# A change to a kernel

A Trainium2 kernel in Tile for eight cores. Each change is traced through the code before it is run; then its result is given, and at the end why.

## The reference

~~~python
import numpy as np
import jax
import jax.numpy as jnp
def _softmax(x, axis=-1):
    return jax.nn.softmax(x, axis=axis)
def _gelu(x):
    return jax.nn.gelu(x, approximate=True)
def _silu(x):
    return jax.nn.silu(x)
def _sigmoid(x):
    return jax.nn.sigmoid(x)
def _layernorm(x, axis=-1, eps=1e-05):
    m = jnp.mean(x, axis=axis, keepdims=True)
    v = jnp.var(x, axis=axis, keepdims=True)
    return (x - m) / jnp.sqrt(v + eps)
def _scatter_add(tgt, idx, src, axis=0):
    return tgt.at[idx].add(src)
def _segment_sum(src, seg, n):
    return jax.ops.segment_sum(src, seg, n)
kernel_name = 'mk_audio_tower_d1_tok_aud1d512_r4_9e9fda'
def setup_float32(seed: int=0):
    np.random.seed(seed)
    _w = jnp.asarray
    def _rec_inputs():
        import jax
        import jax.numpy as jnp
        _rk = jax.random.key(0)
        x = -0.00238186 + 1.00146 * jax.random.normal(jax.random.fold_in(_rk, 1), (64, 5000), jnp.float32)
        return x
    x = _rec_inputs()
    def _L0_tok_setup():
        import jax, jax.numpy as jnp
        import numpy as np
        B, E, G, P = (8, 16, 5000, 128)
        MASK_DENSITY = 0.1
        key = jax.random.key(0)
        k_x, k_w, k_m = jax.random.split(key, 3)
        x = jax.random.normal(k_x, (B, G), dtype=jnp.float32)
        weight = jax.random.normal(k_w, (E, G, P), dtype=jnp.float32) * 0.01
        bias = jnp.zeros((E, P), dtype=jnp.float32)
        mask = (jax.random.uniform(k_m, (G, P)) < MASK_DENSITY).astype(jnp.float32)
        return {'x': x, 'weight': weight, 'bias': bias, 'mask': mask}
    _L0_tok_all = _L0_tok_setup()
    _L0_tok_in = {k: v for k, v in _L0_tok_all.items() if k in ('weight', 'bias', 'mask')}
    del _L0_tok_all
    def _L0_attn_setup():
        import jax, jax.numpy as jnp
        import numpy as np
        EPS = 1e-12
        key = jax.random.key(0)
        x = jax.random.normal(key, (8, 512, 128), dtype=jnp.float32)
        return {'x': x}
    _L0_attn_all = _L0_attn_setup()
    _L0_attn_in = {k: v for k, v in _L0_attn_all.items() if k in ()}
    del _L0_attn_all
    def _L0_ffn_setup():
        import jax, jax.numpy as jnp
        import numpy as np
        B, S, D, F, E, NS, K = (2, 512, 128, 512, 8, 2, 2)
        key = jax.random.key(0)
        ks = jax.random.split(key, 6)
        scale = 0.02
        def p(k, shape):
            return jax.random.normal(k, shape, jnp.float32) * scale
        return {'x': jax.random.normal(ks[0], (B, S, D), jnp.float32), 'gate_w': p(ks[1], (E, D)), 'gate_b': jnp.zeros((E,), jnp.float32), 'sw1': p(ks[2], (NS, F, D)), 'sb1': jnp.zeros((NS, F), jnp.float32), 'sw2': p(ks[3], (NS, D, F)), 'sb2': jnp.zeros((NS, D), jnp.float32), 'rw1': p(ks[4], (E, F, D)), 'rb1': jnp.zeros((E, F), jnp.float32), 'rw2': p(ks[5], (E, D, F)), 'rb2': jnp.zeros((E, D), jnp.float32)}
    _L0_ffn_all = _L0_ffn_setup()
    _L0_ffn_in = {k: v for k, v in _L0_ffn_all.items() if k in ('gate_w', 'gate_b', 'sw1', 'sb1', 'sw2', 'sb2', 'rw1', 'rb1', 'rw2', 'rb2')}
    del _L0_ffn_all
    return {'x': x, 'L0_tok_weight': _L0_tok_in['weight'], 'L0_tok_bias': _L0_tok_in['bias'], 'L0_tok_mask': _L0_tok_in['mask'], 'L0_ffn_gate_w': _L0_ffn_in['gate_w'], 'L0_ffn_gate_b': _L0_ffn_in['gate_b'], 'L0_ffn_sw1': _L0_ffn_in['sw1'], 'L0_ffn_sb1': _L0_ffn_in['sb1'], 'L0_ffn_sw2': _L0_ffn_in['sw2'], 'L0_ffn_sb2': _L0_ffn_in['sb2'], 'L0_ffn_rw1': _L0_ffn_in['rw1'], 'L0_ffn_rb1': _L0_ffn_in['rb1'], 'L0_ffn_rw2': _L0_ffn_in['rw2'], 'L0_ffn_rb2': _L0_ffn_in['rb2']}
def reference_float32(x, L0_tok_weight, L0_tok_bias, L0_tok_mask, L0_ffn_gate_w, L0_ffn_gate_b, L0_ffn_sw1, L0_ffn_sb1, L0_ffn_sw2, L0_ffn_sb2, L0_ffn_rw1, L0_ffn_rb1, L0_ffn_rw2, L0_ffn_rb2):
    import jax
    import jax.numpy as jnp
    def _L0_tok_ref(x, weight, bias, mask):
        import jax, jax.numpy as jnp
        import numpy as np
        B, E, G, P = (8, 16, 5000, 128)
        MASK_DENSITY = 0.1
        W = weight * mask[None, :, :]
        out = jnp.einsum('bg,egp->bep', x, W)
        return out + bias[None, :, :]
    def _L0_attn_ref(x):
        import jax, jax.numpy as jnp
        import numpy as np
        EPS = 1e-12
        xn = x / (jnp.linalg.norm(x, axis=-1, keepdims=True) + EPS)
        scores = jnp.einsum('bid,bjd->bij', xn, xn)
        scores = scores * scores
        weights = jax.nn.softmax(scores, axis=-1)
        context = jnp.einsum('bij,bjd->bid', weights, x)
        return context
    def _L0_ffn_ref(x, gate_w, gate_b, sw1, sb1, sw2, sb2, rw1, rb1, rw2, rb2):
        import jax, jax.numpy as jnp
        import numpy as np
        B, S, D, F, E, NS, K = (2, 512, 128, 512, 8, 2, 2)
        b, s, d = x.shape
        t = x.reshape(-1, d)
        T = t.shape[0]
        hs = jax.nn.gelu(jnp.einsum('td,nfd->ntf', t, sw1) + sb1[:, None, :], approximate=False)
        shared = jnp.einsum('ntf,ndf->td', hs, sw2) + sb2.sum(axis=0)
        logits = t @ gate_w.T + gate_b
        probs = jax.nn.softmax(logits, axis=-1)
        top_v, top_i = jax.lax.top_k(probs, K)
        cw = jnp.zeros_like(probs).at[jnp.arange(T)[:, None], top_i].add(top_v)
        hr = jax.nn.gelu(jnp.einsum('td,efd->etf', t, rw1) + rb1[:, None, :], approximate=False)
        oe = jnp.einsum('etf,edf->etd', hr, rw2) + rb2[:, None, :]
        routed = jnp.einsum('etd,te->td', oe, cw)
        return (shared + routed).reshape(b, s, d)
    h = _L0_tok_ref(x, L0_tok_weight, L0_tok_bias, L0_tok_mask)
    h = h + _L0_attn_ref(_layernorm(h, axis=-1))
    h = h + _L0_ffn_ref(_layernorm(h, axis=-1), L0_ffn_gate_w, L0_ffn_gate_b, L0_ffn_sw1, L0_ffn_sb1, L0_ffn_sw2, L0_ffn_sb2, L0_ffn_rw1, L0_ffn_rb1, L0_ffn_rw2, L0_ffn_rb2)
    return h
_drawn_inputs = setup_float32
def setup_float32(seed=0):
    import zlib
    import numpy as np
    out = dict(_drawn_inputs(seed))
    spreads = {'L0_tok_bias': (0.0, 0.1),
     'L0_ffn_gate_b': (0.0, 0.1),
     'L0_ffn_sb1': (0.0, 0.1),
     'L0_ffn_sb2': (0.0, 0.1),
     'L0_ffn_rb1': (0.0, 0.668),
     'L0_ffn_rb2': (0.0, 0.1)}
    factors = {}
    for name, (base, spread) in spreads.items():
        noise = np.random.default_rng([zlib.crc32(name.encode()), seed]).standard_normal(out[name].shape)
        drawn = base * np.exp(spread * noise) if base else spread * noise
        out[name] = jnp.asarray(drawn.astype(out[name].dtype))
    for name, factor in factors.items():
        out[name] = (out[name] * factor).astype(out[name].dtype)
    return out
def setup_inputs():
    return {k: jnp.asarray(v).astype(jnp.bfloat16) for k, v in setup_float32(0).items()}
def reference(**inputs):
    out = reference_float32(**{k: v.astype(jnp.float32) for k, v in inputs.items()})
    return jax.tree.map(lambda v: v.astype(jnp.bfloat16), out)
~~~

## The kernel

This version passes the check below.

~~~python
import ml_dtypes
import numpy as np
from concourse import bass, mybir
from concourse.masks import make_identity
from concourse.libnrt import PhysicalAddress, get_dma_mask_from_physical, logical_to_physical_core_id
BF = mybir.dt.bfloat16
F32 = mybir.dt.float32
U32 = mybir.dt.uint32
ALU = mybir.AluOpType
ACTF = mybir.ActivationFunctionType
ENG = mybir.EngineType
AX = mybir.AxisListType
GROUPS = [list(range(8))]
NG = 625
PG, JG = 125, 5
PM = 112
BIG = 1e30
SUBS = tuple((e, 1) for e in range(16))
NP = 2
FIN = ((0, 2, 128), (2, 4, 128), (6, 2, 128))
FSEM = (0, 1, NP + 3)
ORDER = {
    13: ((13, (0, 1, 2)),),
    14: ((14, (0, 1, 2)), (13, (3, 4)), (14, (3, 4))),
}
def input_shard_spec():
    g = ("core_a", "core_b", "hbm")
    q = ("core_b", "hbm")
    return {
        "x": (None, g),
        "L0_tok_weight": (None, g, None),
        "L0_tok_mask": (g, None),
        "L0_ffn_rw1": ("core_a", q, None),
        "L0_ffn_rw2": ("core_a", None, q),
        "L0_ffn_sw1": ("core_a", q, None),
        "L0_ffn_sw2": ("core_a", None, q),
        "L0_ffn_rb1": ("core_a", q),
        "L0_ffn_sb1": ("core_a", q),
    }
def _consts():
    a = np.zeros((128, 319), np.float32)
    p = np.arange(128)[:, None]
    q = np.arange(32)[None, :]
    a[:, 0:32] = np.where((p % 32) // 16 == q // 16, 0.0, BIG)
    a[:, 32:160] = np.eye(128) - 1.0 / 128
    b = a[:, 160:]
    for h in range(2):
        for r in range(8):
            for i in range(8):
                b[h * 64 + r * 8 + i, 15 + 2 * h + 16 * i] = 1.0
                b[h * 64 + r * 8 + i, 143 + 2 * i + h] = 1.0
    return a.astype(ml_dtypes.bfloat16)
def kernel(tc, ins, outs):
    nc = tc.nc
    out = outs[0]
    x_d, w_d, m_d = ins["x"], ins["L0_tok_weight"], ins["L0_tok_mask"]
    ca_d = nc.inline_tensor(_consts(), name="kconst")
    with (
        tc.sbuf_pool(name="sb", bufs=1) as sb,
        tc.psum_pool(name="ps", bufs=1) as ps,
        tc.manual_schedule(engines={ENG.PE, ENG.Activation, ENG.DVE, ENG.SP, ENG.Pool}),
    ):
        def st(shape, dt, name):
            return sb.tile(shape, dt, name=name)
        def pt(shape, dt, name, tag):
            return ps.tile(shape, dt, name=name, tag=tag, bufs=1)
        ca = st([128, 319], BF, "ca")
        cb = ca[:, 160:319]
        cc_ = st([16, 128], BF, "cc_")
        idt = st([128, 128], BF, "idt")
        ident = idt[:]
        bigm = ca[:, 0:32]
        cent = ca[:, 32:160]
        x_s = st([64, NG], BF, "x_s")
        mask = st([PG, JG * 128], BF, "mask")
        wt = st([PG, 16, JG * 128], BF, "wt")
        wm = [st([PG, n, JG * 128], BF, f"wm{i}") for i, (_, n) in enumerate(SUBS)]
        part = [st([64, 256], BF, f"part{i}") for i in range(8)]
        got = [st([128, 256], BF, f"got{i}") for i in range(4)]
        fin = [st([q, n * 64 // q, 2, 128], BF, f"fin{r}") for r, n, q in FIN]
        zer = st([128, 512], BF, "zer")
        perm = st([128, 128], F32, "perm")
        xT = st([PG, JG, 64], BF, "xT")
        w1n = st([128, 5, 128], BF, "w1n")
        w2n = st([64, 5, 2, 128], BF, "w2n")
        w1c = st([128, 5, 128], BF, "w1c")
        w2a = st([128, 2, 128], BF, "w2a")
        w1a = st([128, 2, 128], BF, "w1a")
        wsh2 = st([128, 1, 2, 128], BF, "wsh2")
        wsh34 = st([128, 2, 2, 128], BF, "wsh34")
        wall = [st([128, 8, 2, 128], BF, f"wall{k}") for k in range(5)]
        tokb = st([16, 128], BF, "tokb")
        b2s = st([128, 128], BF, "b2s")
        gw = st([8, 128], BF, "gw")
        gwc = st([8, 128], BF, "gwc")
        gb = st([8, 1], BF, "gb")
        gwT = st([128, 8], BF, "gwT")
        wT = st([128, 32], BF, "wT")
        tT = st([128, 128], BF, "tT")
        t = st([128, 128], BF, "t")
        eps = st([128, 1], F32, "eps")
        iota = st([128, 8], F32, "iota")
        cwe = st([128, 32], BF, "cwe")
        cT = st([128, 128], BF, "cT")
        nc.vector.memset(zer[:], 0.0)
        make_identity(nc, idt[:])
        nc.vector.memset(eps[:], 1e-5)
        for f in fin:
            nc.vector.memset(f[:], 0.0)
        junk = st([128, 1], F32, "junk")
        nc.scalar.activation(junk[:], eps[:], ACTF.Sqrt)
        wt1 = pt([128, 512], F32, "wps", "W")
        def warm(wps, n, cols=512):
            for _ in range(n):
                nc.tensor.matmul(wps[:, 0:cols], zer[:, 0:128], zer[:, 0:cols], start=True, stop=True)
        with tc.collective(
            replica_groups=GROUPS,
            shared_outs=[g[:] for g in got] + [w[:] for w in wall + fin],
            sems=NP + 5,
        ) as cc:
            nc.sync.dma_start(out=mask[0:PM, :], in_=m_d[0 : PM * JG, :].rearrange("(p j) d -> p (j d)", j=JG))
            nc.scalar.dma_start(out=x_s[:], in_=x_d[:, :])
            nc.sync.dma_start(
                out=wt[PM:PG, :, :], in_=w_d[:, PM * JG : NG, :].rearrange("e (p j) d -> p e (j d)", j=JG)
            )
            nc.scalar.dma_start(
                out=mask[PM:PG, :], in_=m_d[PM * JG : NG, :].rearrange("(p j) d -> p (j d)", j=JG)
            )
            for e0, n in SUBS:
                for c0, c1 in ((0, 384), (384, 640)) if e0 >= 14 else ((0, 640),):
                    nc.sync.dma_start(
                        out=wt[0:PM, e0 : e0 + n, c0:c1],
                        in_=w_d[e0 : e0 + n, 0 : PM * JG, :].rearrange("e (p j) d -> p e (j d)", j=JG)[:, :, c0:c1],
                    )
            nc.sync.dma_start(out=ca[:], in_=ca_d[:, :])
            rw1, sw1 = ins["L0_ffn_rw1"], ins["L0_ffn_sw1"]
            rw2, sw2 = [ins[f"L0_ffn_{n}"].rearrange("e (p h) f -> p e h f", h=2) for n in ("rw2", "sw2")]
            nc.sync.dma_start(out=w1n[:, 0:2, :], in_=rw1[0:2].rearrange("e f d -> f e d"))
            nc.sync.dma_start(out=w2n[:, 0:2, :, :], in_=rw2[:, 0:2])
            nc.sync.dma_start(out=w1n[:, 2:4, :], in_=rw1[2:4].rearrange("e f d -> f e d"))
            nc.sync.dma_start(out=w1n[:, 4:5, :], in_=sw1.rearrange("e f d -> f e d"))
            nc.sync.dma_start(out=w2n[:, 2:4, :, :], in_=rw2[:, 2:4])
            nc.sync.dma_start(out=w2n[:, 4:5, :, :], in_=sw2)
            nc.gpsimd.dma_start(out=tokb[:], in_=ins["L0_tok_bias"][:, :])
            nc.gpsimd.dma_start(out=gw[:], in_=ins["L0_ffn_gate_w"][:, :])
            nc.gpsimd.dma_start(out=gb[:], in_=ins["L0_ffn_gate_b"][:].rearrange("(e a) -> e a", a=1))
            rb1 = ins["L0_ffn_rb1"].rearrange("(a e) f -> a e f", a=1)
            nc.gpsimd.dma_start(out=w1a[127:128, :, :], in_=rb1[:, 0:2, :])
            for w, k in ((wsh2, 2), (wsh34, 3)):
                nc.gpsimd.dma_start(out=w[127:128, 0:1, 0, :], in_=rb1[:, k : k + 1, :])
            nc.gpsimd.dma_start(
                out=wsh34[127:128, 1:2, 0, :], in_=ins["L0_ffn_sb1"].rearrange("(a e) f -> a e f", a=1)
            )
            nc.gpsimd.memset(tT[:], 1.0)
            nc.gpsimd.tensor_copy(
                cc_[:].rearrange("e (b c) -> e b c", c=16), idt[0:16, 0:16].unsqueeze(1).to_broadcast([16, 8, 16])
            )
            nc.gpsimd.tensor_copy(
                perm[:].rearrange("k (h i) -> k h i", h=2), idt[:].rearrange("k (i h) -> k h i", h=2)
            )
            nc.gpsimd.memset(cwe[:], 0.0)
            nc.gpsimd.memset(cT[:], 0.0)
            nc.gpsimd.memset(cwe[:, 8:10], 1.0)
            nc.gpsimd.memset(b2s[:], 0.0)
            b2dma = []
            for g in range(4):
                b2dma.append(
                    nc.sync.dma_start(out=b2s[32 * g : 32 * g + 8, :], in_=ins["L0_ffn_rb2"][:, :])
                )
                b2dma.append(
                    nc.sync.dma_start(out=b2s[32 * g + 8 : 32 * g + 10, :], in_=ins["L0_ffn_sb2"][:, :])
                )
            nc.gpsimd.iota(
                iota[:], pattern=[[1, 8]], base=0, channel_multiplier=0, allow_small_or_imprecise_dtypes=True
            )
            warm(wt1, 7)
            xps = pt([PG, JG, 64], BF, "xps", "A2")
            for j in range(JG):
                nc.tensor.transpose(xps[:, j, :], x_s[:, j : NG : JG], idt[0:64, 0:64])
            nc.scalar.copy(xT[:], xps[:])
            warm(wt1, 4)
            incs = {}
            pos = []
            for i, (e0, n) in enumerate(SUBS):
                for c0, c1 in ((0, 384), (384, 640)) if e0 >= 13 else ((0, 640),):
                    (nc.gpsimd if (e0, c0) == (13, 384) else nc.vector).tensor_tensor(
                        out=wm[i][:, :, c0:c1],
                        in0=wt[:, e0 : e0 + n, c0:c1],
                        in1=mask[:, c0:c1].unsqueeze(1).to_broadcast([PG, n, c1 - c0]),
                        op=ALU.mult,
                    )
                if e0 == 6:
                    h_ps = pt([128, 128], F32, "h_ps", "B")
                    hT_ps = pt([128, 128], F32, "hT_ps", "W")
                    nc.tensor.matmul(h_ps[:], cc_[:], tokb[:], start=True, stop=False)
                    nc.tensor.matmul(hT_ps[:], tokb[:], cc_[:], start=True, stop=True)
                pos.append(pt([64, n * 128], F32, f"po{i}", f"A{i % 3}"))
                for i2, js in ORDER.get(e0, ((i, range(JG)),)):
                    for j in js:
                        nc.tensor.matmul(
                            pos[i2][:], xT[:, j, :], wm[i2][:, :, j * 128 : (j + 1) * 128],
                            start=(j == 0), stop=(j == JG - 1),
                        )
                    if JG - 1 in js:
                        nc.scalar.copy(part[i2 // 2][:, (i2 % 2) * 128 : (i2 % 2) * 128 + 128], pos[i2][:])
                for q in {9: (4, 0, 1, 2, 3), 14: (5, 6), 15: (7,)}.get(e0, ()):
                    gq, hq = q // 2, q % 2
                    incs[q] = cc.remote_dma_broadcast_einops(
                        got[gq][64 * hq : 64 * hq + 64, :], part[q][:],
                        remote_sem=cc.sems[gq // 3], local_sem=cc.sems[NP + 4],
                        rearrange="R (S b) f -> S (R b) f", sizes=dict(S=8, b=8),
                    )
            hT_v = hT_ps[:].rearrange("d (b e) -> d b e", e=16)
            def consume(i):
                if i == 1:
                    cc.wait_inc(cc.sems[0], sum(incs[j] for j in range(6)), acquire=[g[:] for g in got[0:3]])
                elif i == 3:
                    cc.wait_inc(cc.sems[1], incs[6] + incs[7], acquire=[got[3][:]])
                es = [(4 * i + k, got[i][:, k * 128 : (k + 1) * 128]) for k in range(2)]
                for e, g in es:
                    nc.tensor.matmul(h_ps[:], cb[:, 15 - e : 143 - e], g, start=False, stop=(e == 13))
                for e, g in es:
                    nc.tensor.matmul(
                        hT_v[:, :, e : e + 3 : 2], g, cb[:, 143:159].rearrange("p (b h) -> p b h", h=2),
                        start=False, stop=True, skip_group_check=True,
                    )
            nc.vector.tensor_scalar(
                out=gwc[:], in0=gw[:], scalar1=gw[:, 127:128], scalar2=0.5, op0=ALU.subtract, op1=ALU.mult
            )
            nc.vector.tensor_scalar(out=gwc[:, 127:128], in0=gb[:], scalar1=0.5, scalar2=None, op0=ALU.mult)
            consume(1)
            consume(0)
            consume(2)
            for k in range(2):
                nc.vector.tensor_scalar(
                    out=w1c[:, k, :], in0=w1n[:, k, :], scalar1=w1n[:, k, 127:128], scalar2=None, op0=ALU.subtract
                )
            wp1 = pt([128, 2, 128], BF, "wp1", "A1")
            for k in range(2):
                nc.tensor.transpose(wp1[:, k, :], w1c[:, k, :], ident)
            wp2 = pt([128, 2, 128], BF, "wp2", "A2")
            for k in range(2):
                for hf in range(2):
                    nc.tensor.transpose(wp2[:, k, 64 * hf : 64 * hf + 64], w2n[:, k, hf, :], idt[0:64, 0:64])
            def perm2(ap):
                return ap.rearrange("f e (p h) -> f e h p", h=2)
            def unperm2(ap):
                return ap.rearrange("f e (h p) -> f e h p", h=2)
            nc.vector.tensor_copy(w1a[0:127, :, :], wp1[0:127, :, :])
            def share(k, src):
                incs[10 + k] = cc.remote_dma_broadcast_einops(
                    wall[k][:].rearrange("p r a d -> p r (a d)"), src.rearrange("p a d -> p (a d)"),
                    remote_sem=cc.sems[NP + max(k - 2, 0)], local_sem=cc.sems[NP + 4], repeat="R p f -> S p R f",
                )
            def center(k):
                nc.gpsimd.tensor_scalar(
                    out=w1c[:, k, :], in0=w1n[:, k, :], scalar1=w1n[:, k, 127:128], scalar2=None, op0=ALU.subtract
                )
            center(2)
            center(3)
            consume(3)
            gp = pt([128, 8], BF, "gp", "A0")
            nc.tensor.transpose(gp[:], gwc[:], idt[0:8, 0:8])
            bs1 = st([128, 6], F32, "bs1")
            mv1 = st([128, 2], F32, "mv1")
            hT = st([128, 128], BF, "hT")
            nc.scalar.copy(perm2(w2a[:]), unperm2(wp2[:]))
            nc.scalar.copy(hT[:], hT_ps[:])
            share(0, w2a[:])
            share(1, w1a[:])
            center(4)
            nc.vector.bn_stats(out=bs1[:], in_=h_ps[:])
            nc.vector.bn_aggr(out=mv1[:], in_=bs1[:])
            h = st([128, 128], F32, "h")
            nc.scalar.copy(h[:], h_ps[:])
            pq = st([128, 2], F32, "pq")
            nc.scalar.activation(pq[:, 0:1], mv1[:, 1:2], ACTF.Sqrt, bias=1e-5)
            nc.scalar.activation(pq[:, 1:2], mv1[:, 1:2], ACTF.Sqrt, scale=128.0)
            hm = st([128, 128], F32, "hm")
            nc.gpsimd.tensor_scalar(
                out=hm[:], in0=h[:], scalar1=mv1[:, 0:1], scalar2=None, op0=ALU.subtract
            )
            nc.scalar.activation(junk[:], eps[:], ACTF.Exp)
            wt2 = pt([128, 512], F32, "wt2", "W")
            hC_ps = pt([128, 128], F32, "hC_ps", "A1")
            nc.tensor.matmul(hC_ps[:], cent, hT[:], start=True, stop=True)
            warm(wt2, 2)
            hC = st([128, 128], BF, "hC")
            nc.vector.tensor_copy(hC[:], hC_ps[:])
            G = pt([128, 32], F32, "G", "A2")
            for g in range(4):
                sl = slice(32 * g, 32 * g + 32)
                nc.tensor.matmul(G[sl, :], hC[:, sl], hC[:, sl], start=True, stop=True, tile_position=(0, 32 * g))
            wpa = pt([128, 3, 128], BF, "wpa", "A0")
            wpb = pt([128, 3, 128], BF, "wpb", "B")
            for k in range(3):
                for hf in range(2):
                    nc.tensor.transpose(
                        wpb[:, k, 64 * hf : 64 * hf + 64], w2n[:, k + 2, hf, :], idt[0:64, 0:64]
                    )
            for k in range(3):
                nc.tensor.transpose(wpa[:, k, :], w1c[:, k + 2, :], ident)
            warm(wt2, 1)
            nc.scalar.copy(perm2(wsh2[:, :, 1, :]), unperm2(wpb[:, 0:1, :]))
            nc.vector.scalar_tensor_tensor(
                out=pq[:, 1:2], in0=pq[:, 0:1], scalar=1e-12, in1=pq[:, 1:2], op0=ALU.mult, op1=ALU.add
            )
            nc.vector.tensor_copy(gwT[:], gp[:])
            rq = st([128, 2], F32, "rq")
            nc.vector.reciprocal(out=rq[:], in_=pq[:])
            rrow = st([128, 32], F32, "rrow")
            nc.vector.transpose(out=rrow[:], in_=rq[:, 1:2].to_broadcast([128, 32]))
            P = st([128, 32], F32, "P")
            nc.vector.scalar_tensor_tensor(
                out=P[:], in0=G[:], scalar=rq[:, 1:2], in1=rrow[:], op0=ALU.mult, op1=ALU.mult
            )
            S = st([128, 32], F32, "S")
            nc.vector.scalar_tensor_tensor(
                out=S[:], in0=P[:], scalar=-1.0, in1=P[:], op0=ALU.mult, op1=ALU.mult
            )
            nc.tensor.matmul(wt2[0:32, 0:32], S[:], S[:], start=True, stop=True)
            warm(wt2, 1)
            warm(wt2, 1, 256)
            ns = st([128, 32], F32, "ns")
            nmx = st([128, 1], F32, "nmx")
            nc.vector.tensor_tensor_reduce(
                out=ns[:], in0=bigm, in1=S[:], scale=1.0, scalar=3e38, op0=ALU.add, op1=ALU.min,
                accum_out=nmx[:],
            )
            ew = st([128, 32], BF, "ew")
            rs = st([128, 1], F32, "rs")
            nc.scalar.activation(ew[:], ns[:], ACTF.Exp, bias=nmx[:], scale=-1.0)
            xl = st([128, 128], BF, "xl")
            nc.vector.tensor_scalar(
                out=xl[:], in0=hm[:], scalar1=rq[:, 0:1], scalar2=None, op0=ALU.mult
            )
            nc.vector.tensor_copy(wsh34[0:127, :, 0, :], wpa[0:127, 1:3, :])
            nc.vector.transpose(out=wT[:], in_=ew[:])
            nc.vector.reduce_sum(out=rs[:], in_=ew[:], axis=AX.X)
            nc.vector.tensor_copy(wsh2[0:127, 0, 0, :], wpa[0:127, 0, :])
            rr = st([128, 1], F32, "rr")
            hce = st([128, 129], F32, "hce")
            hc = hce[:, 0:128]
            nc.vector.tensor_scalar(
                out=hce[:, 128:129], in0=rs[:], scalar1=float(np.sqrt(128e-5)), scalar2=None, op0=ALU.mult
            )
            c_ps = pt([128, 128], F32, "c_ps", "A1")
            for g in range(4):
                sl = slice(32 * g, 32 * g + 32)
                nc.tensor.matmul(
                    c_ps[sl, :], wT[sl, :], xl[sl, :], start=True, stop=True, tile_position=(32 * g, 32 * g)
                )
            warm(wt2, 2)
            share(2, wsh2[:, 0, :, :])
            nc.vector.scalar_tensor_tensor(
                out=hc, in0=hm[:], scalar=rs[:], in1=c_ps[:], op0=ALU.mult, op1=ALU.add
            )
            sq = st([128, 129], F32, "sq")
            ssq = st([128, 1], F32, "ssq")
            nc.vector.tensor_tensor_reduce(
                out=sq[:], in0=hce[:], in1=hce[:], scale=1.0, scalar=0.0, op0=ALU.mult, op1=ALU.add,
                accum_out=ssq[:],
            )
            warm(wt2, 3)
            nc.vector.tensor_copy(perm2(wsh34[:, :, 1, :]), unperm2(wpb[:, 1:3, :]))
            for k in range(3, 5):
                share(k, wsh34[:, k - 3, :, :])
            sd = st([128, 1], F32, "sd")
            nc.scalar.activation(sd[:], ssq[:], ACTF.Sqrt, scale=1.0 / 128)
            r2 = st([128, 1], F32, "r2")
            nc.vector.reciprocal(out=r2[:], in_=sd[:])
            nc.vector.reciprocal(out=rr[:], in_=rs[:])
            nc.vector.tensor_scalar(out=t[:], in0=hc, scalar1=r2[:], scalar2=None, op0=ALU.mult)
            h2 = st([128, 128], F32, "h2")
            nc.vector.scalar_tensor_tensor(
                out=h2[:], in0=c_ps[:], scalar=rr[:], in1=h[:], op0=ALU.mult, op1=ALU.add
            )
            tT_ps = pt([128, 128], BF, "tT_ps", "W")
            nc.tensor.transpose(tT_ps[:], t[:], ident)
            oh = pt([128, 128], F32, "oh", "A2")
            nc.tensor.matmul(oh[:], perm[:], h2[:], start=True, stop=True)
            nc.vector.tensor_copy(
                tT[0:127, :].rearrange("d (h p) -> d h p", h=2),
                tT_ps[0:127, :].rearrange("d (p h) -> d h p", h=2),
            )
            lg_ps = pt([128, 8], F32, "lg_ps", "B")
            top = st([128, 8], F32, "top")
            idx = st([128, 8], U32, "idx")
            idf = st([128, 2], F32, "idf")
            th = st([128, 8], F32, "th")
            sel0 = st([128, 8], F32, "sel0")
            sel1 = st([128, 8], F32, "sel1")
            d1 = st([128, 8], F32, "d1")
            pe = st([128, 8], F32, "pe")
            se = st([128, 1], F32, "se")
            cw = st([128, 8], F32, "cw")
            def gate_a():
                nc.vector.max(out=top[:], in_=lg_ps[:])
            def gate_b():
                nc.vector.tensor_scalar(out=d1[:], in0=th[:], scalar1=1.0, scalar2=None, op0=ALU.add)
                nc.vector.max_index(out=idx[:], in_max=top[:], in_values=lg_ps[:])
                nc.vector.tensor_copy(idf[:], idx[:, 0:2])
                nc.vector.tensor_scalar(
                    out=sel0[:], in0=iota[:], scalar1=idf[:, 0:1], scalar2=None, op0=ALU.is_equal
                )
                nc.vector.tensor_scalar(
                    out=sel1[:], in0=iota[:], scalar1=idf[:, 1:2], scalar2=None, op0=ALU.is_equal
                )
                nc.vector.reciprocal(out=d1[:], in_=d1[:])
                nc.vector.tensor_tensor(out=sel0[:], in0=sel0[:], in1=sel1[:], op=ALU.add)
                nc.vector.tensor_scalar(
                    out=pe[:], in0=d1[:], scalar1=-0.5, scalar2=None, op0=ALU.add, op1=ALU.add, accum_out=se[:]
                )
                nc.vector.reciprocal(out=se[:], in_=se[:])
                for dst in (cwe[:, 0:8], cw[:]):
                    nc.vector.scalar_tensor_tensor(
                        out=dst, in0=pe[:], scalar=se[:], in1=sel0[:], op0=ALU.mult, op1=ALU.mult
                    )
            acc = [st([128, 128], F32, f"acc{a}") for a in range(2)]
            accb = [st([128, 128], BF, f"accb{a}") for a in range(2)]
            res = st([128, 128], BF, "res")
            hgs = {}
            def W1(k, r):
                return wall[1][:, r, k, :] if k < 2 else wall[k][:, r, 0, :]
            def W2(k, r):
                return wall[0][:, r, k, :] if k < 2 else wall[k][:, r, 1, :]
            def mm1(k):
                if k == 0:
                    cc.wait_inc(cc.sems[NP], sum(incs[10 + j] for j in range(3)), acquire=[w[:] for w in wall[0:3]])
                if k > 2:
                    cc.wait_inc(cc.sems[NP + k - 2], incs[10 + k], acquire=[wall[k][:]])
                cuts = {0: (0, 2, 8), 3: (0, 4, 8), 4: (0, 5, 7, 8)}.get(k, (0, 8))
                if k == 0:
                    hps = [pt([128, 2, 128], F32, "hp00", "W"), pt([128, 6, 128], F32, "hp01", "A0")]
                else:
                    hps = [pt([128, 8, 128], F32, f"hp{k}", f"A{k % 3}")]
                def hp(r0, r1):
                    if k == 0 and r0 >= 2:
                        return hps[1][:, r0 - 2 : r1 - 2, :]
                    return hps[0][:, r0:r1, :]
                for r in range(8):
                    if (k, r) == (0, 2):
                        nc.tensor.matmul(lg_ps[:], tT[:], gwT[:], start=True, stop=True)
                        gate_a()
                    nc.tensor.matmul(hp(r, r + 1)[:, 0, :], W1(k, r), tT[:], start=True, stop=True)
                for r0, r1 in zip(cuts, cuts[1:]):
                    hg = st([128, r1 - r0, 128], BF, f"hg{k}{r0}")
                    nc.scalar.activation(hg[:], hp(r0, r1), ACTF.Gelu)
                    for r in range(r0, r1):
                        hgs[k, r] = hg[:, r - r0, :]
                    if (k, r0) == (0, 0):
                        nc.scalar.activation(th[:], lg_ps[:], ACTF.Tanh, bias=top[:, 0:1], scale=-1.0)
            os_ = {}
            def mm2(k, pe_only=False, dve_only=False):
                if k < 4:
                    if not dve_only:
                        if k >= 2:
                            os_[k] = [
                                pt([128, 128], F32, f"o{k}{a}", tag)[:]
                                for a, tag in enumerate(("B", "A2") if k == 2 else ("W", "A0"))
                            ]
                        else:
                            o = pt([128, 2, 128], F32, f"o{k}", "BW"[k % 2])
                            os_[k] = [o[:, a, :] for a in range(2)]
                        for a in range(2):
                            for c in range(4):
                                nc.tensor.matmul(
                                    os_[k][a], hgs[k, 4 * a + c], W2(k, 4 * a + c),
                                    start=(c == 0), stop=(c == 3),
                                )
                    if pe_only:
                        return
                    o = os_[k]
                    for a in range(2):
                        e = 4 * a + k
                        if (k, a) == (0, 1):
                            nc.vector.tensor_scalar(
                                out=acc[1][:], in0=o[a], scalar1=cw[:, e : e + 1], scalar2=None, op0=ALU.mult
                            )
                        else:
                            dst = accb[a] if k == 3 else acc[a]
                            nc.vector.scalar_tensor_tensor(
                                out=dst[:], in0=o[a], scalar=cw[:, e : e + 1], in1=acc[a][:],
                                op0=ALU.mult, op1=ALU.add,
                            )
                    if k == 3:
                        nc.vector.tensor_tensor(out=accb[0][:], in0=accb[0][:], in1=accb[1][:], op=ALU.add)
                else:
                    for r in range(8):
                        nc.tensor.matmul(osh[:], hgs[k, r], W2(k, r), start=False, stop=(r == 7))
                    nc.vector.tensor_tensor(out=res[:], in0=osh[:], in1=accb[0][:], op=ALU.add)
            mm1(0)
            nc.vector.tensor_copy(acc[0][:], oh[:])
            mm1(1)
            mm1(2)
            gate_b()
            for g in range(4):
                sl = slice(32 * g, 32 * g + 32)
                nc.vector.transpose(out=cT[sl, sl], in_=cwe[sl, :])
            mm2(0, pe_only=True)
            mm1(3)
            mm2(0, dve_only=True)
            mm2(1)
            mm1(4)
            mm2(2)
            mm2(3)
            osh = pt([128, 128], F32, "osh", "B")
            nc.tensor.matmul(osh[:], cT[:], b2s[:], start=True, stop=False)
            mm2(4)
            cc.wait_inc(
                cc.sems[NP + 4], len(incs) * nc.gpsimd.remote_dma_broadcast_local_sem_inc,
                acquire_for_writing=[p[:] for p in part] + [w2a[:], w1a[:], wsh2[:], wsh34[:]],
                block_collective=True,
            )
            for arm in tc.SwitchCoreId([ENG.Pool], n=256):
                rank = arm.logical % 8
                node = arm.node_id_4
                if True:
                    dst = PhysicalAddress.from_phys(
                        logical_to_physical_core_id(arm.logical - rank, node), node_id=node
                    )
                    mask_ = get_dma_mask_from_physical(arm.pa.phys, dst.phys)
                    fi = [i for i, (r, n, q) in enumerate(FIN) if r <= rank < r + n][0]
                    p0 = 64 * (rank - FIN[fi][0]) % FIN[fi][2]
                    slot = 64 * (rank - FIN[fi][0]) // FIN[fi][2]
                    pieces = [
                        (
                            [bass.Src(res[64 * hf : 64 * hf + 64, :])],
                            [
                                bass.Dst(
                                    fin[fi][p0 : p0 + 64, slot, hf, :],
                                    rid=dst.rid, pnc=dst.pnc, write_sem=cc.sems[FSEM[fi]].sem,
                                )
                            ],
                        )
                        for hf in range(2)
                    ]
                    cc.remote_dma_fused([bass.RemoteDMATransfer(dma_engine_mask=mask_, pieces=pieces)])
                if not rank:
                    for i, (r0, n, _) in enumerate(FIN):
                        tot = 0
                        for r in range(r0, r0 + n):
                            src = logical_to_physical_core_id(arm.logical + r, node)
                            tot += bin(get_dma_mask_from_physical(src, arm.pa.phys)).count("1")
                        cc.wait_inc(cc.sems[FSEM[i]], tot, acquire=[fin[i][:]])
        o_v = out[:, :, :].flatten()
        for f, (r, n, q) in zip(fin, FIN):
            o_dma = nc.sync.dma_start(
                out=o_v[r * 16384 : (r + n) * 16384].rearrange("(s q f) -> q s f", q=q, f=256),
                in_=f[:].rearrange("q s h d -> q s (h d)"),
            )
            if not r:
                for d in b2dma[0:3]:
                    tc.add_manual_dep(o_dma.ins, d.ins.name, mybir.DependencyInfo(mybir.DependencyClass.Sync, mybir.DependencyReason.DATA), reason="b2s loaded")
~~~

## The check

Each version is built for the chip and then run in the instruction-level simulator with its race detector on. The run must end, and the outputs must be finite and agree with the reference within bounds. A version can fail by a data race, a semaphore race, a deadlock, NaN or inf, wrong values, a read of memory that it has not written, or a refusal by the build. The simulator fills memory that was never written with NaN and refuses most reads of bytes that still belong to an earlier tile. Tile gives a tile its slot at its first write; tiles of one tag take their slots in the order in which the code first writes them, while other ready work may be reordered; a deadlock over slots is found when the kernel is built. The race detector takes semaphore waits and drains, with what follows from them, as order. Queue order serves between TensorE's matmuls and transposes, except in the row-tile case below; on another engine it does not order a compute instruction's write after an earlier compute instruction's read, whatever the distance. It also counts as data races, when nothing orders them, two engines on one PSUM bank and 32-partition quadrant, reads included; two matmuls from different row tiles of one tiling mode into one bank and quadrant; and two Pool instructions in which different Q7 cores both read or both write the same 16 partitions, the cores being counted from each operand's start partition. A wait on an engine's compute instruction covers its earlier compute instructions. Most reads of SBUF or PSUM bytes last written under another tensor's name are refused, padding included.

## Change 1, to the kernel above

~~~diff
--- before.py
+++ after.py
@@ -141,7 +141,6 @@
             nc.sync.dma_start(out=w1n[:, 4:5, :], in_=sw1.rearrange("e f d -> f e d"))
             nc.sync.dma_start(out=w2n[:, 2:4, :, :], in_=rw2[:, 2:4])
             nc.sync.dma_start(out=w2n[:, 4:5, :, :], in_=sw2)
-            nc.gpsimd.dma_start(out=tokb[:], in_=ins["L0_tok_bias"][:, :])
             nc.gpsimd.dma_start(out=gw[:], in_=ins["L0_ffn_gate_w"][:, :])
             nc.gpsimd.dma_start(out=gb[:], in_=ins["L0_ffn_gate_b"][:].rearrange("(e a) -> e a", a=1))
             rb1 = ins["L0_ffn_rb1"].rearrange("(a e) f -> a e f", a=1)
@@ -179,11 +178,18 @@
                 nc.tensor.transpose(xps[:, j, :], x_s[:, j : NG : JG], idt[0:64, 0:64])
             nc.scalar.copy(xT[:], xps[:])
             warm(wt1, 4)
+            def after(later, earlier):
+                tc.add_manual_dep(
+                    later.ins,
+                    earlier.ins.name,
+                    mybir.DependencyInfo(mybir.DependencyClass.Sync, mybir.DependencyReason.DATA),
+                    reason="issue order",
+                )
             incs = {}
             pos = []
             for i, (e0, n) in enumerate(SUBS):
                 for c0, c1 in ((0, 384), (384, 640)) if e0 >= 13 else ((0, 640),):
-                    (nc.gpsimd if (e0, c0) == (13, 384) else nc.vector).tensor_tensor(
+                    prod = (nc.gpsimd if (e0, c0) == (13, 384) else nc.vector).tensor_tensor(
                         out=wm[i][:, :, c0:c1],
                         in0=wt[:, e0 : e0 + n, c0:c1],
                         in1=mask[:, c0:c1].unsqueeze(1).to_broadcast([PG, n, c1 - c0]),
@@ -192,8 +198,6 @@
                 if e0 == 6:
                     h_ps = pt([128, 128], F32, "h_ps", "B")
                     hT_ps = pt([128, 128], F32, "hT_ps", "W")
-                    nc.tensor.matmul(h_ps[:], cc_[:], tokb[:], start=True, stop=False)
-                    nc.tensor.matmul(hT_ps[:], tokb[:], cc_[:], start=True, stop=True)
                 pos.append(pt([64, n * 128], F32, f"po{i}", f"A{i % 3}"))
                 for i2, js in ORDER.get(e0, ((i, range(JG)),)):
                     for j in js:
@@ -203,6 +207,8 @@
                         )
                     if JG - 1 in js:
                         nc.scalar.copy(part[i2 // 2][:, (i2 % 2) * 128 : (i2 % 2) * 128 + 128], pos[i2][:])
+                if e0 == 9:
+                    after(nc.gpsimd.dma_start(out=tokb[:], in_=ins["L0_tok_bias"][:, :]), prod)
                 for q in {9: (4, 0, 1, 2, 3), 14: (5, 6), 15: (7,)}.get(e0, ()):
                     gq, hq = q // 2, q % 2
                     incs[q] = cc.remote_dma_broadcast_einops(
@@ -218,11 +224,11 @@
                     cc.wait_inc(cc.sems[1], incs[6] + incs[7], acquire=[got[3][:]])
                 es = [(4 * i + k, got[i][:, k * 128 : (k + 1) * 128]) for k in range(2)]
                 for e, g in es:
-                    nc.tensor.matmul(h_ps[:], cb[:, 15 - e : 143 - e], g, start=False, stop=(e == 13))
+                    nc.tensor.matmul(h_ps[:], cb[:, 15 - e : 143 - e], g, start=(e == 4), stop=(e == 13))
                 for e, g in es:
                     nc.tensor.matmul(
                         hT_v[:, :, e : e + 3 : 2], g, cb[:, 143:159].rearrange("p (b h) -> p b h", h=2),
-                        start=False, stop=True, skip_group_check=True,
+                        start=True, stop=(i == 3), skip_group_check=True,
                     )
             nc.vector.tensor_scalar(
                 out=gwc[:], in0=gw[:], scalar1=gw[:, 127:128], scalar2=0.5, op0=ALU.subtract, op1=ALU.mult
@@ -258,7 +264,9 @@
                 )
             center(2)
             center(3)
+            nc.tensor.matmul(h_ps[:], cc_[:], tokb[:], start=False, stop=False)
             consume(3)
+            nc.tensor.matmul(hT_ps[:], tokb[:], cc_[:], start=False, stop=True, skip_group_check=True)
             gp = pt([128, 8], BF, "gp", "A0")
             nc.tensor.transpose(gp[:], gwc[:], idt[0:8, 0:8])
             bs1 = st([128, 6], F32, "bs1")
@@ -551,4 +559,4 @@
             )
             if not r:
                 for d in b2dma[0:3]:
-                    tc.add_manual_dep(o_dma.ins, d.ins.name, mybir.DependencyInfo(mybir.DependencyClass.Sync, mybir.DependencyReason.DATA), reason="b2s loaded")
+                    after(o_dma, d)
~~~

### Trace

1. Hunks, in the diff's order.
 - The `tokb` load leaves its early place on the Pool queue. It touches `tokb` [16,128] BF.
 - A helper `after(later, earlier)` is defined. It adds a Sync dependency.
 - The masking multiply's handle is kept as `prod`.
 - The two bias matmuls at `e0 == 6` go. They touch `h_ps` (tag B) and `hT_ps` (tag W). The `pt()` calls stay.
 - At `e0 == 9` the `tokb` load is issued on Pool after `prod`.
 - In `consume`, the `h_ps` matmul takes `start=(e == 4)`. The `hT_v` matmul takes `start=True, stop=(i == 3)`.
 - Around `consume(3)`, the bias matmul into `h_ps` is added before and the one into `hT_ps` after, both `start=False`.
 - The output's manual dependencies now go through `after`.

2. The moved load. At `e0 == 9` the inner loop has one trip, (0, 640), because 9 < 13, so `prod` is the DVE multiply for `wm[9]`. `after(nc.gpsimd.dma_start(out=tokb...), prod)` makes Pool wait for that multiply. Can this close a cycle? The multiply needs `wt[:, 9]` and `mask`, whose DMAs sit on SP and Activation and wait for nothing from Pool. The Pool work queued behind it is the broadcasts of `part[4]` and `part[0..3]`, which need the copies up to expert 9, and later the (13, 384) multiply. None feeds the expert-9 multiply, so no cycle appears here.

3. Who reads `tokb`, and is it written first? The readers are now the two bias matmuls around `consume(3)`, both after the DMA in the code. They get a tracked wait on its completion. The writer fills all 16 rows and 128 columns that are read, under the name `tokb`. No other tensor is named for those bytes. That question closes on `out=tokb[:]`.

4. Slots. Tag W holds `wt1`, then `hT_ps`, `wt2`, `tT_ps`, and so on. Tag B holds `h_ps`, then `wpb`, `lg_ps`, and so on. The first write of `h_ps` and `hT_ps` moves from `e0 == 6` to `consume(1)`. The last `warm(wt1, 4)` is before the loop, and `wt2` is first written after `nc.scalar.copy(hT[:], hT_ps[:])`. `wpb` is first written after `nc.scalar.copy(h[:], h_ps[:])`. Order of first writes inside each tag is unchanged, so no slot deadlock follows.

5. The `h_ps` group. The calls run `consume(1)`, `consume(0)`, `consume(2)`, then the bias matmul, then `consume(3)`.
 - `consume(1)`: `es` gives e = 4 and 5. e = 4 has `start=True`, covers all 128 partitions and 128 columns, and sets every bit. e = 5 adds.
 - `consume(0)`: e = 0, 1 add. `consume(2)`: e = 8, 9 add.
 - The bias matmul `cc_.T @ tokb` with `start=False` adds on set bits.
 - `consume(3)`: e = 12, 13 add, and e = 13 stops.
 Does any `start=True` land in that bank meanwhile? `hT_ps` is under another tag, so its clears are in another bank. The `wp1`, `wp2` transposes use A1 and A2. The sum in `h_ps` is complete.

6. The `hT_ps` group. The written columns are `hT_v[:, :, e : e + 3 : 2]` with `hT_v` viewing column 16b + e. One matmul therefore writes columns 16b + e and 16b + e + 2 for b = 0..7, which is 16 columns of 128, across 128 partitions.
 - e = 4 writes tokens 4, 6; e = 5 writes 5, 7; e = 0 writes 0, 2; e = 1 writes 1, 3.
 - e = 8 writes 8, 10; e = 9 writes 9, 11; e = 12 writes 12, 14; e = 13 writes 13, 15.
 The eight column sets are disjoint, so `start=True` on each does not lose data from one to the next. The Trainium skill's PSUM page says `first_mm` clears the bits, not the data. Up to here every column holds its true product.

7. But what are the bits after the eighth matmul? By the same page, each `first_mm` clears the bits of the whole 2 KiB bank in the quadrants written, then sets only its own columns; a strided output sets bits only on the columns it addresses. `hT_ps` is 128 fp32 columns, 512 bytes, inside one bank. Trip by trip:
 - after e = 4: set at tokens 4, 6.
 - after e = 5: set at 5, 7 only.
 - middle, after e = 9: set at 9, 11 only.
 - after e = 13: set at 13, 15 only. That is 16 columns of 128.
 The next TensorE write there is `nc.tensor.matmul(hT_ps[:], tokb[:], cc_[:], start=False, stop=True, skip_group_check=True)`. It covers all 128 columns. It adds at tokens 13 and 15 and overwrites at the other 14 tokens, 112 columns, because their bits are clear. Those columns hold the bias alone and the expert product is lost. Queue order makes this the same on every schedule.

8. Could the build or the simulator refuse first? Both `hT_ps` matmul kinds carry `skip_group_check=True`, and the `h_ps` group has one start and one stop, so no group check refuses either. Operands are BF on both sides in SBUF with fp32 PSUM output, K = 16 at partition 0 for the bias, as a legal shape. The bias matmuls start at row 0, and the K = 128 ones use the full array, so they are not two row tiles of one tiling mode.

9. Does an ordering fault come earlier? The Activation copy `nc.scalar.copy(hT[:], hT_ps[:])` follows the last bias matmul in the code and depends on it. The DVE `bn_stats` read and the later Activation copy of `h_ps` touch another bank, and their order is untouched by the diff. The `b2dma` hunk writes the same dependency through a helper of the same arguments, so it changes nothing.

10. Does the loss reach the output visibly? `hT` feeds `hC_ps = cent @ hT`, then `G`, then `P = G * rq * rrow`, where `rq` comes from the correct `h_ps`. True h has variance near 5000·0.1·0.0001 = 0.05 from the product plus 0.01 from the bias. With the bias alone the diagonal of `G` is about 0.01·128 instead of 0.06·128, so P on the diagonal falls from 1 to about 1/6 and the squared score from 1 to about 0.03. The self weight among 16 tokens falls from about e/(e+15) = 0.15 to about 0.064. The context changes by about 0.09 of a unit-variance `xl`, against h of standard deviation about 0.24. That enters `h2`, `t` and the output directly, at roughly a tenth or more of its size. It is far above bf16 rounding.

11. Can it become NaN instead? The scores stay small and finite, `nmx` is a finite minimum, `rs` is a positive sum, and `rq` comes from the true variance. No NaN follows.

12. Weighing. The load move, the slots, the `h_ps` group and the dependencies hold. The bit clearing by the repeated `start=True` on `hT_ps` is certain on every schedule and raises no error. The forecast is finite but wrong output values, with the scores computed mostly from the bias.

Verdict before the run: it gives wrong values (chance of passing: 4 in 100).

### Result

The version gave wrong values.

~~~text
AssertionError: relative error 1.811857e-01 > 2e-2
assert 0.18118573582481062 < 0.02
~~~

## Trying a fix

Step 7 found this fault. The relative error 1.811857e-01, against the bound 2e-2, fits its 112 columns of `hT_ps` left holding bias alone. A repair must leave all 128 columns' bits set before the late bias matmul, so only expert 4's matmul, the first issued, may start.

~~~diff
--- before.py
+++ after.py
@@ -229,5 +229,5 @@
                     nc.tensor.matmul(
                         hT_v[:, :, e : e + 3 : 2], g, cb[:, 143:159].rearrange("p (b h) -> p b h", h=2),
-                        start=True, stop=(i == 3), skip_group_check=True,
+                        start=(e == 4), stop=(i == 3), skip_group_check=True,
                     )
             nc.vector.tensor_scalar(
~~~

Expert 4 clears the bank's bits once. The seven later matmuls meet clear bits on their own 16 columns each, overwrite and set them, so 8 x 16 = 128 columns are set and the bias adds everywhere. The new risk is that a matmul without start first touches columns last written as `wt1`; with clear bits that is an overwrite and no read. Slots and waits stay as they were, so a pass is likely. Chance of passing: 90 in 100.

The patched version passed the check.

The pass confirms the repaired values and that `wt1` being the earlier tile in `hT_ps`'s slot brought no refusal; nothing was run on a chip. The patch cures the fault and adds no wait. It gives up nothing of the change: the `tokb` load stays after `prod` and both bias matmuls stay around `consume(3)`.

## Why change 1 failed

The rule is that of the Trainium skill's PSUM page: a matmul with `first_mm` clears bits over the whole bank in the quadrants it writes, while a strided output sets them only on the columns it addresses. Before the change the bias matmul came first, started alone and set the bits on every column of `hT_ps`; none of the strided matmuls started. On a chip the clearing is as measured on trn2, with no error raised.

The trace in hindsight. Step 7 decided it, with step 6 giving the columns. Step 10 carries the loss to the output; its figures are rough estimates from the input scales, and the message confirms only that the error exceeds the bound.

Step 4 holds: `consume(1)` comes after the loop, so the first writes of `h_ps` and `hT_ps` move there, and the order inside tags W and B is unchanged. Step 9 is loose in one detail: the helper passes `reason="issue order"` where the old call passed `reason="b2s loaded"`; the two instructions and the dependency class are the same.

The runs settle the doubts about the build, deadlock and the moved load: the failing version was built and ran to the comparison, and the patched version, which keeps the moved load, passed.

To carry over. When a seed matmul over a whole PSUM tile is moved from before strided partial-column matmuls to after them, follow the written bits of the bank matmul by matmul: in each quadrant only the first may start, or the late addition overwrites every column whose bits a later start cleared and no later matmul set again.
